# A change to a kernel

A Trainium2 kernel in raw Bass. Each change is traced through the code before it is run; then its result is given, and at the end why.

## The inputs

The reference program's inputs, by name, type and shape:

~~~text
x: float32 [32, 64, 512]
ctx_4096: float32 [32, 64, 512]
mask_1x1xSxS2_ff0: float32 [1, 1, 64, 64]
g_xattn: float32 [1]
g_ffn: float32 [1]
L0_xattn_Wq: float32 [4096, 512]
L0_xattn_Wk: float32 [1024, 512]
L0_xattn_Wv: float32 [1024, 512]
L0_xattn_Wo: float32 [512, 4096]
L0_xattn_q_norm_w: float32 [128]
L0_xattn_k_norm_w: float32 [128]
L0_ffn_gate_w: float32 [16, 512]
L0_ffn_w_gate_up: float32 [16, 256, 512]
L0_ffn_w_down: float32 [16, 512, 128]
L0_ffn_shared_w_gate_up: float32 [1024, 512]
L0_ffn_shared_w_down: float32 [512, 512]
~~~

## The kernel

This version passes the check below. Parts that the changes do not touch are left out, as marked.

~~~python
from contextlib import ExitStack
import numpy as np
import concourse.bass as bass
from concourse import mybir
F32 = mybir.dt.float32
F32R = mybir.dt.float32r
BF16 = mybir.dt.bfloat16
I32 = mybir.dt.int32
U32 = mybir.dt.uint32
ALU = mybir.AluOpType
ACT = mybir.ActivationFunctionType
AX = mybir.AxisListType.X
P = 128
B, S, D = 32, 64, 512
T = B * S
KD = D // P
H, KVH, HD = 32, 8, 128
HG = H // KVH
NT = T // P
CT = 2 * P
NC = T // CT
CB = CT // S
STEPS = KVH * NC
E, EI = 16, 128
SI = 512
NB = (2 * T + E * (P - 1)) // P
PAIRS = (NB - 3) // 2
EPS = 1e-5
LN2_GROUPS = ((0, 8), (8, 14), (14, 16))
KV_PIECES = ((0, 1024), (1024, 2048), (2048, 4096), (4096, 6144), (6144, 8192))
def build(nc, x, ctxT, wk, wv, w_att, w_shd, mask, g_x, g_f, q_w, k_w, gate, w_gu, w_dn, out):
    kbuf = nc.dram_tensor("kbuf", [STEPS, P, CT], F32, kind="Internal").ap()
    vbuf = nc.dram_tensor("vbuf", [STEPS, P, CT], F32, kind="Internal").ap()
    h2buf = nc.dram_tensor("h2buf", [T, D], F32, kind="Internal").ap()
    ybuf = nc.dram_tensor("ybuf", [NB * P, D], F32, kind="Internal").ap()
    slotbuf = nc.dram_tensor("slotbuf", [NB * P, 1], I32, kind="Internal").ap()
# ... lines 37 to 40 left out
    with ExitStack() as ctx:
        def sb(name, shape, dt=F32, stack=ctx):
            return stack.enter_context(nc.sbuf_tensor(name, shape, dt))
        def sem(name):
            return ctx.enter_context(nc.semaphore(name))
        ident = sb("ident", [P, P])
# ... lines 47 to 66 left out
        with ExitStack() as a:
            W = [[sb(f"w{p}{'hl'[q]}", [P, 4096], F32R, a) for q in range(2)] for p in range(2)]
# ... lines 69 to 153 left out
        PS = [ctx.enter_context(nc.psum_tensor(f"ps{q}", [P, 512], F32)) for q in range(8)]
# ... lines 155 to 165 left out
        w0_in, w_hi, w_lo, acc_zero = sem("w0_in"), sem("w_hi"), sem("w_lo"), sem("acc_zero")
        wr_in, kt_in, vt_in = sem("wr_in"), sem("kt_in"), sem("vt_in")
        q_done, q_copy, q_sq, ss_done, q_var, q_rt = (
            sem("q_done"), sem("q_copy"), sem("q_sq"), sem("ss_done"), sem("q_var"), sem("q_rt"))
# ... lines 170 to 172 left out
        ss_turned, v_split, pT_hi = sem("ss_turned"), sem("v_split"), sem("pT_hi")
        pT_done, pT_evac, pv_done, a_hi, a_lo, o_done, acc_done = (
            sem("pT_done"), sem("pT_evac"), sem("pv_done"), sem("a_hi"), sem("a_lo"), sem("o_done"),
            sem("acc_done"))
# ... lines 177 to 201 left out
        def _(sp):
# ... lines 203 to 205 left out
            for z, (c0, c1) in enumerate(KV_PIECES):
                if z == 3:
                    sp.dma_start(xt[0][:], x[0]).then_inc(x_in, 16)
                src = (wk, wv)[c0 // 4096][:, c0 % 4096:c0 % 4096 + c1 - c0]
                sp.dma_start(accf[:, c0:c1], src).then_inc(kvw_in[z], 16)
            sp.dma_start(qkw[:, 0:1], q_w).then_inc(setup_in, 16)
            sp.dma_start(qkw[:, 1:2], k_w).then_inc(setup_in, 16)
# ... lines 213 to 240 left out
            sp.dma_start(graw[:], gate).then_inc(g_in, 16)
            def next_loads(i, x_tiles=None):
                sp.wait_ge(s_done, i + 1)
                sp.dma_start(kt[:].rearrange("p b t -> p (b t)"), kbuf[i + 1]).then_inc(kt_in, 16)
                sp.wait_ge(v_split, 2 * i + 2)
                sp.dma_start(vt[:].rearrange("p b t -> p (b t)"), vbuf[i + 1]).then_inc(vt_in, 16)
                if x_tiles is not None:
                    x_tiles()
                sp.wait_ge(w_hi, i + 8)
                sp.wait_ge(w_lo, i + 8)
                sp.dma_start(wraw[:], w_att[i + NC]).then_inc(wr_in, 16)
# ... lines 252 to 258 left out
                def x_tiles():
                    for q in range(2):
                        sp.wait_ge(x1_done, 2 * t + 1 + q)
                        sp.dma_start(xt3[q][:], x[2 * t + 2 + q]).then_inc(x3_in[q], 16)
# ... lines 263 to 287 left out
            def load_gate_up(c, done=wgu_in):
                sp.wait_ge(gu_done, 8 * c + 8)
                sp.dma_start(wgu[:, bass.ds(4 * c, 4), :],
                             w_gu[bass.ds(4 * c, 4)].rearrange("e p n -> p e n")).then_inc(done, 16)
# ... lines 292 to 296 left out
            def store_block(b, q):
                sp.wait_ge(ye_ok, b + 3)
                sp.dma_start(y_t[b], ye[q][:]).then_inc(y_st[q], 16)
# ... lines 300 to 310 left out
        def _(pool):
            pool.memset(mhalf[:], -0.5).then_inc(pool_const, 1)
            pool.memset(ident[:], 0.0).then_inc(ident_ok, 1)
            pool.wait_ge(ident_ok, 1)
            pool.affine_select(out=ident[:], in_=ident[:], compare_op=ALU.not_equal, fill=1.0, base=0,
# ... lines 316 to 335 left out
            pool.wait_ge(kvw_lo, len(KV_PIECES))
            pool.memset(accf[:, 4096:8192], 0.0).then_inc(acc_zero, 1)
            pool.wait_ge(hT_lo, NT)
            pool.wait_ge(v_stored, 16 * NT + 16)
            pool.wait_ge(k_stored, 16 * NT + 16)
            pool.memset(ones32[:], 1.0).then_inc(acc_zero, 1)
            for t in (ah, al):
                pool.memset(t[:, 1].rearrange("p h b s -> p (h b s)").bitcast(F32), 0.0).then_inc(acc_zero, 1)
            def inverse_root(j):
                pool.wait_ge(q_var, j + 1)
                pool.tensor_tensor(qr[:], qv[:], mhalf[:, 0:8], ALU.pow).then_inc(q_rt, 1)
            def split_v(j):
                pool.wait_ge(vt_in, 16 * j + 16)
                pool.wait_ge(pv_done, 2 * j + 2)
                pool.sem_inc(pool_mark, 1)
                pool.tensor_copy(vhl[0][:], vt[:]).then_inc(v_split, 1)
                pool.wait_ge(v_split, 2 * j + 1)
                pool.tensor_tensor(vhl[1][:], vt[:], vhl[0][:], ALU.subtract).then_inc(v_split, 1)
# ... lines 354 to 356 left out
            pool.wait_ge(w_lo, 8)
            pool.memset(accf[:, 0:4096], 0.0).then_inc(acc_zero, 1)
            with pool.Fori(1, STEPS) as j:
                inverse_root(j)
# ... lines 361 to 364 left out
            pool.wait_ge(shd_hi, 1)
            pool.wait_ge(o_done, 2 * STEPS + 1)
            pool.tensor_tensor(W[1][0][:, 2048:4096], draw[:], W[1][0][:, 0:2048], ALU.subtract).then_inc(shd_lo, 1)
            pool.wait_ge(slot_ok, 1)
            pool.wait_ge(zero_st, 16)
            for s in range(2):
                for n in range(NT):
                    pool.indirect_dma_start(slotbuf, bass.IndirectOffsetOnAxis(sli[:, s, n:n + 1], 0),
                                            tok[:, n:n + 1], None).then_inc(scat, 16)
            pool.wait_ge(sidx_ok, 1)
            for q in range(4):
                pool.wait_ge(h2_stored[q], 16 * (NT // 4) + 16)
            def gather_block(b, q):
                pool.wait_ge(xgT_done, b + 1)
                pool.tensor_copy(icur[q][:], sidx[:, bass.ds(b, 1)]).then_inc(ic_ok, 1)
                pool.wait_ge(ic_ok, b + 1)
                pool.sem_inc(pool_mark, 1)
                pool.indirect_dma_start(xg[q][:], None, h2buf,
                                        bass.IndirectOffsetOnAxis(icur[q][:, 0:1], 0)).then_inc(xg_in[q], 16)
# ... lines 384 to 395 left out
        def group_of(n):
            return 1 + sum(n >= n1 for n0, n1 in LN2_GROUPS)
        def h2_ready(n):
            if n < 4:
                return h2_done, n + 1
            return (h2_done, 5 + (n - 5) // 2) if n % 2 else (h2_act, 1 + (n - 4) // 2)
        def pv_view(bp, b2):
            return PS[4 + b2][:, bp * 256:(bp + 1) * 256].rearrange("p (h s) -> p h s", s=S)
        def split_product(pe, dst, l_hi, l_lo, r_hi, r_lo, first, last):
            pe.matmul(dst, l_hi, r_lo, start=first, stop=False)
            pe.matmul(dst, l_lo, r_hi, start=False, stop=False)
            return pe.matmul(dst, l_hi, r_hi, start=False, stop=last)
        @block.tensor
        def _(pe):
# ... lines 410 to 413 left out
            def kv_half(j, cp, tt):
                for k in range(KD):
                    if j == 0 and k % 2 == 0:
                        pe.wait_ge(kvw_lo, k // 2 + 1)
                    w = slice((j % 2) * 2048 + k * 512, (j % 2) * 2048 + (k + 1) * 512)
                    ts = slice(tt * P, (tt + 1) * P)
                    mm = split_product(pe, PS[j][:], c_hi[cp][:, k, ts], c_lo[cp][:, k, ts],
                                       W[j // 2][0][:, w], W[j // 2][1][:, w], k == 0, k == KD - 1)
                return mm
            with pe.Fori(0, NC // 2) as m:
                for cp in range(2):
                    for tt in range(2):
# ... lines 426 to 443 left out
                        for j in range(2):
# ... lines 445 to 448 left out
                            mm.then_inc(kT_done, 1)
            def q_head(hp, h, chunk, w):
                for k in range(KD):
                    c0 = k * 512 + (2 * hp + h) * P
                    hc = [hT[:, bass.ds(chunk, 1), x_, k, :].rearrange("p a t -> p (a t)") for x_ in range(2)]
                    mm = split_product(pe, PS[hp][:, h * CT:(h + 1) * CT], w[0][:, c0:c0 + P],
                                       w[1][:, c0:c0 + P], hc[0], hc[1], k == 0, k == KD - 1)
                return mm
            def scores(j):
                pe.wait_ge(q_copy, 2 * j + 2)
                pe.wait_ge(kt_in, 16 * j + 16)
                for hp in range(2):
                    for b in range(CB):
                        for h in range(2):
                            mm = pe.matmul(PS[3][h * S:(h + 1) * S, (CB * hp + b) * S:(CB * hp + b + 1) * S],
                                           qs[:, hp, b, h], kt[:, b, :], start=True, stop=True)
                mm.then_inc(s_done, 1)
            def q_sums(j):
                pe.wait_ge(q_sq, 2 * j + 2)
                squares = sq[:].rearrange("p a b h s -> p (a b) (h s)")
                for r in range(4):
                    rows = slice(32 * r, 32 * r + 32)
                    mm = pe.matmul(PS[2][rows, 0:256], ones32[:], squares[:, :, rows], start=True, stop=True)
                mm.then_inc(ss_done, 1)
            def project_out(bp, w_o, heads):
                for h in heads:
                    c0 = 2048 + h * 512
                    lh, ll = (t[:, bp, h].rearrange("p b s -> p (b s)") for t in (ah, al))
                    mm = split_product(pe, PS[6 + bp][:], lh, ll, w_o[0][:, c0:c0 + 512],
                                       w_o[1][:, c0:c0 + 512], h == 0, h == HG - 1)
                if heads[-1] == HG - 1:
                    mm.then_inc(o_done, 1)
            def transpose_probs(i):
                for m in range(4):
                    if m % 2 == 0:
                        pe.wait_ge(p_ready, 2 * i + 1 + m // 2)
                    src = pb[:, CB * (m // 2) + 2 * (m % 2):CB * (m // 2) + 2 * (m % 2) + 2, :]
                    mm = pe.transpose(PS[2 + m % 2][:, m // 2 * P:(m // 2 + 1) * P], src.rearrange("p b s -> p (b s)"), ident[:])
                mm.then_inc(pT_done, 1)
            def probs_v(i):
                pe.wait_ge(v_split, 2 * i + 2)
                pe.wait_ge(a_hi, 4 * i + 4)
                pe.wait_ge(a_lo, 4 * i + 4)
                for bp in range(2):
                    pe.wait_ge(pT_hi, 2 * i + 1 + bp)
                    pe.wait_ge(pT_evac, 2 * i + 1 + bp)
                    for z, (v_part, p_part) in enumerate(((0, 1), (1, 0), (0, 0))):
                        for b2 in range(2):
                            rows = slice(b2 * S, (b2 + 1) * S)
                            mm = pe.matmul(PS[4 + b2][:, bp * 256:(bp + 1) * 256], vhl[v_part][rows, bp, :],
                                           pt[p_part][rows, bp, :], start=(z == 0), stop=(z == 2))
                            if bp == 1 and z == 2:
                                mm.then_inc(pv_done, 1)
            def step(i, chunk_q, w_q, w_o, w_before, q_ready, o_ready):
                if q_ready is not None:
                    pe.wait_ge(w_lo, q_ready)
                pe.wait_ge(q_sq, 2 * i + 1)
                q_head(0, 0, chunk_q, w_q)
                q_head(0, 1, chunk_q, w_q).then_inc(q_done, 1)
                pe.wait_ge(q_sq, 2 * i + 2)
                q_head(1, 0, chunk_q, w_q)
                transpose_probs(i)
                q_head(1, 1, chunk_q, w_q).then_inc(q_done, 1)
                probs_v(i)
                scores(i + 1)
                q_sums(i + 1)
                pe.wait_ge(acc_done, 2 * i + 1)
                project_out(1, w_before, (0, 1, 2, 3))
                pe.wait_ge(w_lo, o_ready)
                pe.wait_ge(a_hi, 4 * i + 6)
                pe.wait_ge(a_lo, 4 * i + 6)
                pe.wait_ge(acc_done, 2 * i + 2)
                project_out(0, w_o, (0, 1, 2, 3))
            pe.wait_ge(w_lo, 4)
            for hp in range(2):
                q_head(hp, 0, 0, W[0])
                q_head(hp, 1, 0, W[0]).then_inc(q_done, 1)
            scores(0)
            pe.wait_ge(acc_zero, 4)
            q_sums(0)
            def group(i0, p, last=False):
                step(i0, 1, W[p], W[p], W[1 - p], None, i0 + 8)
                with pe.Fori(0, NC - 2) as t:
                    step(i0 + 1 + t, t + 2, W[p], W[p], W[p], None, i0 + 8)
                if not last:
                    step(i0 + NC - 1, 0, W[1 - p], W[p], W[p], i0 + 12, i0 + 8)
            with pe.Fori(0, KVH // 2 - 1) as gg:
                for p in range(2):
                    group(2 * NC * gg + NC * p, p)
            group(STEPS - 2 * NC, 0)
            group(STEPS - NC, 1, last=True)
            pe.wait_ge(acc_done, 2 * STEPS - 1)
            pe.wait_ge(a_hi, 4 * STEPS)
            pe.wait_ge(a_lo, 4 * STEPS)
            project_out(1, W[1], (0, 1, 2, 3))
            transpose_probs(STEPS - 1)
            probs_v(STEPS - 1)
            pe.wait_ge(a_hi, 4 * STEPS + 2)
            pe.wait_ge(a_lo, 4 * STEPS + 2)
            pe.wait_ge(acc_done, 2 * STEPS)
            project_out(0, W[1], (0, 1, 2, 3))
            pe.wait_ge(a_hi, 4 * STEPS + 4)
            pe.wait_ge(a_lo, 4 * STEPS + 4)
            pe.wait_ge(acc_done, 2 * STEPS + 1)
            project_out(1, W[1], (0, 1, 2, 3))
            pe.wait_ge(g_lo_ok, 1)
            def transpose_h2(n):
                pe.wait_ge(*h2_ready(n))
                if n >= 4:
                    pe.wait_ge(h2T_lo, n - 3)
                for k in range(KD):
                    mm = pe.transpose(PS[n % 4][:, k * P:(k + 1) * P], h2[n % 4][:, k * P:(k + 1) * P], ident[:])
                mm.then_inc(h2T_done, 1)
            for n in range(4):
                transpose_h2(n)
            for c in range(4):
                if c < 3:
                    for n in range(4 * c + 4, 4 * c + 8):
                        transpose_h2(n)
                pe.wait_ge(h2T_hi, 4 * c + 4)
                pe.wait_ge(h2T_lo, 4 * c + 4)
                if c == 2:
                    pe.wait_ge(acc_done, 2 * STEPS + 3)
                for k in range(KD):
                    for x_ in (1, 0):
                        mm = pe.matmul(PS[4 + c][:], g_hl[:, k, :], hT[:, 2 * c:2 * c + 2, x_, k, :],
                                       start=(k == 0 and x_ == 1), stop=(k == KD - 1 and x_ == 0))
                mm.then_inc(lg_done, 1)
            def gate_up(c, it, halves=(0, 1)):
                if halves[0] == 0:
                    pe.wait_ge(act_f, 4 * c + it + 1)
                for u in halves:
                    for k in range(KD):
                        c0 = k * 2 * SI + u * SI + it * P
                        mm = split_product(pe, PS[2 * (it % 2) + u][:], W[0][0][:, c0:c0 + P],
                                           W[0][1][:, c0:c0 + P], hT[:, bass.ds(2 * c, 2), 0, k, :],
                                           hT[:, bass.ds(2 * c, 2), 1, k, :], k == 0, k == KD - 1)
                    mm.then_inc(gu_done, 1)
            def down(c, it):
                pe.wait_ge(act_lo, 4 * c + it + 1)
                for tl in range(4):
                    if it == 0:
                        pe.wait_ge(sh_done, 4 * c + tl + 1)
                    c0 = it * 512
                    mm = split_product(pe, PS[4 + tl][:], W[1][1][:, c0 + tl * P:c0 + (tl + 1) * P],
                                       W[1][1][:, 2048 + c0 + tl * P:2048 + c0 + (tl + 1) * P],
                                       W[1][0][:, c0:c0 + 512], W[1][0][:, 2048 + c0:2048 + c0 + 512],
                                       it == 0, it == 3)
                    if it == 3:
                        mm.then_inc(dn_done, 1)
            def shared(c):
                for it in range(3):
                    gate_up(c, it)
                down(c, 0)
                gate_up(c, 3)
                for it in range(1, 4):
                    down(c, it)
# ... lines 606 to 633 left out
            pe.wait_ge(sh_done, 16)
            pe.transpose(PS[7][:, 0:NB], srowf[:], ident[0:NB, 0:NB]).then_inc(srowT, 1)
            gate_up(3, 1)
            gate_up(3, 2)
            def expert_T(b, q):
                pe.wait_ge(xg_in[q], 8 * (b - q) + 16)
                for k in range(KD):
                    mm = pe.transpose(PS[q][:, k * P:(k + 1) * P], xg[q][:, k * P:(k + 1) * P], ident[:])
                mm.then_inc(xgT_done, 1)
            def expert_gate_up(b, q, e, ks):
                for k in ks:
                    mm = pe.matmul(PS[2 + q][:, 0:2 * EI], xgT[q][:, k, :],
                                   wgu[:, bass.ds(e, 1), k * 2 * EI:(k + 1) * 2 * EI].rearrange("p a n -> p (a n)"),
                                   start=(k == 0), stop=(k == KD - 1))
                if ks[-1] == KD - 1:
                    mm.then_inc(eg_done, 1)
            def expert_of(b, early=False):
                e = pe.value_load(ebi[0:1, bass.ds(b, 1)], min_val=0, max_val=E - 1)
                if early:
                    return e, pe.value_load(ebw[0:1, bass.ds(b, 1)], min_val=16, max_val=32)
                return e
            def expert_down(b, q):
                e = expert_of(b)
                pe.wait_ge(eT_evac, b + 1)
                pe.wait_ge(ye_ok, b + 1)
                pe.matmul(PS[5 + q][:], acteT[:], wdn[:, bass.ds(e, 1), :].rearrange("p a n -> p (a n)"),
                          start=True, stop=True).then_inc(ed_done, 1)
# ... lines 661 to 673 left out
            def expert_step(b, q, early=False):
# ... lines 675 to 682 left out
                pe.wait_ge(e_act, b + 1)
                pe.transpose(PS[4][:, 0:P], acte[:], ident[:]).then_inc(eT_done, 1)
                expert_gate_up(b + 1, 1 - q, e, (2, 3))
                expert_down(b, q)
# ... lines 687 to 694 left out
            pe.wait_ge(e_act, NB)
            pe.transpose(PS[4][:, 0:P], acte[:], ident[:]).then_inc(eT_done, 1)
            expert_down(NB - 1, 0)
            pe.wait_ge(ye_ok, NB + 2)
# ... lines 699 to 703 left out
        def _(act):
# ... lines 705 to 707 left out
            act.wait_ge(ctx_in, 16)
            act.copy(c_hi[0][:], craw[:]).then_inc(ctx_hi, 1)
            for z, (c0, c1) in enumerate(KV_PIECES):
                act.wait_ge(kvw_in[z], 16)
                act.copy(W[c0 // 4096][0][:, c0 % 4096:c0 % 4096 + c1 - c0], accf[:, c0:c1]).then_inc(kvw_hi, 1)
            act.wait_ge(setup_in, 96)
            act.activation(tg[:], gcol[:], ACT.Tanh).then_inc(const_act, 1)
            act.wait_ge(const_dve, 1)
            def split_first(slices):
                for z in slices:
                    act.copy(W[0][0][:, z * 512:(z + 1) * 512], accf[:, z * 512:(z + 1) * 512]).then_inc(w_hi, 1)
            def kv_tile(c, n, cp, tt, n_last=False):
                if tt == 1:
                    act.wait_ge(ctx_in, 16 * c + 32)
                    act.copy(c_hi[1 - cp][:], craw[:]).then_inc(ctx_hi, 1)
                for j in range(2):
                    act.wait_ge(k_done, 2 * n + 1 + j)
# ... lines 725 to 731 left out
                for j in range(2):
                    act.wait_ge(v_done, 2 * n + 1 + j)
                    act.copy(vo[:, j * 512:(j + 1) * 512], PS[2 + j][:]).then_inc(v_evac, 1)
                act.wait_ge(hT_done, n + 1)
                act.copy(hT[:, bass.ds(c, 1), 0, :, tt * P:(tt + 1) * P].rearrange("p a k t -> p (a k) t"),
# ... lines 737 to 752 left out
            def q_out(hp, j):
                act.wait_ge(q_done, 2 * j + 1 + hp)
                act.copy(qs[:, hp], q_view(hp)).then_inc(q_copy, 1)
            def squares(hp, j):
                act.wait_ge(ss_done, j + 1)
                act.activation(sq[:, hp], q_view(hp), ACT.Square).then_inc(q_sq, 1)
            def exps(j):
                for hp in range(2):
                    act.wait_ge(s_sub, 2 * j + 1 + hp)
                    act.activation(pb[:, CB * hp:CB * hp + CB, :], pb[:, CB * hp:CB * hp + CB, :], ACT.Exp).then_inc(
                        s_exp, 1)
            for hp in range(2):
                q_out(hp, 0)
                squares(hp, 0)
            split_first(range(4, 8))
            exps(0)
            def probs_hi(i):
                act.wait_ge(pT_done, i + 1)
                for bp in range(2):
                    act.copy(pt[0][:, bp, :], PS[2 + bp][:, 0:HG * S]).then_inc(pT_hi, 1)
            def a_hi_tile(i, bp):
                if bp == 1:
                    act.wait_ge(o_done, 2 * i + 1)
                    act.wait_ge(a_lo, 4 * i + 6)
                for b2 in range(2):
                    act.wait_ge(pv_done, 2 * i + 3 + b2)
                    act.copy(ah[:, bp, :, b2, :], pv_view(bp, b2)).then_inc(a_hi, 1)
            def split_slice(i, w, sl):
                act.wait_ge(wr_in, 16 * i + 16)
                act.copy(w[0][:, bass.ds(sl * 512, 512)] if not isinstance(sl, int) else
                         w[0][:, sl * 512:(sl + 1) * 512], wraw[:]).then_inc(w_hi, 1)
            def act_step(i, w, sl):
                act.wait_ge(s_done, i + 1)
                q_out(0, i + 1)
                squares(0, i + 1)
                probs_hi(i)
                q_out(1, i + 1)
                squares(1, i + 1)
                a_hi_tile(i, 0)
                a_hi_tile(i, 1)
                split_slice(i, w, sl)
                exps(i + 1)
            with act.Fori(0, KVH // 2 - 1) as gg:
                for p in range(2):
                    i0 = 2 * NC * gg + NC * p
                    with act.Fori(0, NC) as t:
                        act_step(i0 + t, W[1 - p], t)
            act.wait_ge(g_in, 16)
            act.wait_ge(const_dve, 2)
            act.copy(g_hl[:, :, 0:E], graw[:].rearrange("p (k e) -> p k e", k=KD)).then_inc(g_hi_ok, 1)
            for p in range(2):
                i0 = STEPS - 2 * NC + NC * p
# ... lines 805 to 810 left out
            act.wait_ge(shd_in, 16)
            act.copy(W[1][0][:, 0:2048], draw[:]).then_inc(shd_hi, 1)
            for n in range(NT):
                act.wait_ge(h2T_done, n + 1)
# ... lines 815 to 822 left out
            for c in range(4):
                act.wait_ge(lg_done, c + 1)
                act.copy(lgT[:, c * 512:(c + 1) * 512], PS[4 + c][0:E, :]).then_inc(lg_evac, 1)
                act.copy(lgT2[:, c * 512:(c + 1) * 512], PS[4 + c][2 * E:3 * E, :]).then_inc(lg_evac, 1)
            def xT_out(b, q):
                act.wait_ge(xgT_done, b + 3)
                act.copy(xgT[q][:].rearrange("p k t -> p (k t)"), PS[q][:]).then_inc(xgT_evac, 1)
            def silu_split(c, first=False):
                for it in range(4):
# ... lines 832 to 840 left out
                    act.wait_ge(act_f, 4 * c + it + 3)
                    act.copy(W[1][1][:, it * 512:(it + 1) * 512], aft[0][:]).then_inc(act_hi, 1)
            silu_split(0, first=True)
            with act.Fori(1, 3) as c:
                silu_split(c)
            silu_split(3)
            def silu(b, q):
                act.wait_ge(eg_done, b + 1)
                act.activation(sge[:], PS[2 + q][:, 0:EI], ACT.Silu).then_inc(e_sil, 1)
            xT_out(1, 1)
            silu(0, 0)
            def act_block(b, q):
                if not isinstance(b, int) or b + 2 < NB:
                    act.wait_ge(eg_done, b + 1)
                    xT_out(b + 2, q)
                act.wait_ge(e_act, b + 1)
                silu(b + 1, 1 - q)
# ... lines 858 to 863 left out
        def _(dve):
# ... lines 865 to 879 left out
            def rest_first(slices):
                for z in slices:
                    dve.wait_ge(w_hi, z + 1)
                    cs = slice(z * 512, (z + 1) * 512)
                    dve.tensor_tensor(W[0][1][:, cs], accf[:, cs], W[0][0][:, cs], ALU.subtract).then_inc(w_lo, 1)
            def kv_tile(c, n, cp, tt, n_last=False):
# ... lines 886 to 890 left out
                dve.wait_ge(ln_mv, n + 1)
                dve.tensor_scalar(ve1[:], mv1[:, 1:2], EPS, None, ALU.add).then_inc(ln_var, 1)
                if tt == 1:
                    dve.wait_ge(ctx_hi, c + 2)
# ... lines 895 to 922 left out
            for n in range(NT - 4, NT):
                kv_tile(n // 2, n, n // 2 % 2, n % 2, n_last=(n == NT - 1))
            def add_out(count, bp, tile):
                dve.wait_ge(o_done, count)
                dst = accf[:, bass.ds(tile * D, D)] if not isinstance(tile, int) else \
                    accf[:, tile * D:(tile + 1) * D]
                dve.tensor_tensor(dst, PS[6 + bp][:], dst, ALU.add).then_inc(acc_done, 1)
            def a_rest(i, bp):
                for b2 in range(2):
                    dve.wait_ge(a_hi, 4 * i + 5 + 2 * bp + b2)
                    dve.tensor_tensor(al[:, bp, :, b2, :], pv_view(bp, b2), ah[:, bp, :, b2, :],
                                      ALU.subtract).then_inc(a_lo, 1)
            def softmax(j, *meanwhile):
                per_row = lambda t: t[:].unsqueeze(2).to_broadcast([P, 8, S])
                dve.wait_ge(ss_done, j + 2)
                dve.transpose(sst[:].rearrange("p b r -> p (b r)"), PS[2][:, 0:256]).then_inc(ss_turned, 1)
                dve.wait_ge(ss_turned, j + 1)
                dve.tensor_scalar(qv[:], sst[:, :, 0], HD * EPS, None, ALU.add).then_inc(q_var, 1)
                half = lambda t, hp: t[:, CB * hp:CB * hp + CB, :]
                half_row = lambda t, hp: t[:, CB * hp:CB * hp + CB].unsqueeze(2).to_broadcast([P, CB, S])
                if meanwhile:
                    meanwhile[0]()
                dve.wait_ge(q_rt, j + 1)
                dve.wait_ge(s_done, j + 1)
                dve.tensor_tensor(pb[:], PS[3][:].rearrange("p (b s) -> p b s", s=S), per_row(qr),
                                  ALU.mult).then_inc(s_scaled, 1)
                dve.wait_ge(s_scaled, j + 1)
                dve.tensor_tensor(pb[:], pb[:], maskb[:].unsqueeze(1).to_broadcast([P, 8, S]),
                                  ALU.add).then_inc(s_masked, 1)
                dve.wait_ge(s_masked, j + 1)
                dve.tensor_reduce(mx[:], pb[:], AX, ALU.max).then_inc(s_max, 1)
                dve.wait_ge(s_max, j + 1)
                for hp in range(2):
                    dve.tensor_tensor(half(pb, hp), half(pb, hp), half_row(mx, hp), ALU.subtract).then_inc(s_sub, 1)
                if meanwhile:
                    meanwhile[1]()
                dve.wait_ge(s_exp, 2 * j + 2)
                dve.tensor_reduce(sm[:], pb[:], AX, ALU.add).then_inc(s_sum, 1)
                dve.wait_ge(s_sum, j + 1)
                dve.reciprocal(rc[:], sm[:]).then_inc(s_rcp, 1)
                dve.wait_ge(s_rcp, j + 1)
                for hp in range(2):
                    dve.tensor_tensor(half(pb, hp), half(pb, hp), half_row(rc, hp), ALU.mult).then_inc(p_ready, 1)
            def probs_lo(i):
                for bp in range(2):
                    dve.wait_ge(pT_hi, 2 * i + 1 + bp)
                    dve.tensor_tensor(pt[1][:, bp, :], PS[2 + bp][:, 0:HG * S], pt[0][:, bp, :],
                                      ALU.subtract).then_inc(pT_evac, 1)
            def slice_lo(i, w, sl):
                dve.wait_ge(w_hi, i + 9)
                ws = bass.ds(sl * 512, 512) if not isinstance(sl, int) else slice(sl * 512, (sl + 1) * 512)
                dve.tensor_tensor(w[1][:, ws], wraw[:], w[0][:, ws], ALU.subtract).then_inc(w_lo, 1)
            def residual(n, b):
                row = acc[:, n, :] if isinstance(n, int) else acc[:, bass.ds(n, 1), :].rearrange("p a d -> p (a d)")
                st = st3[:, n, :] if isinstance(n, int) else st3[:, bass.ds(n, 1), :].rearrange("p a d -> p (a d)")
                dve.wait_ge(x3_in[b], 8 * (n - b) + 16)
                dve.scalar_tensor_tensor(out=row, in0=row, scalar=tg[:, 0:1], in1=xt3[b][:],
                                         op0=ALU.mult, op1=ALU.add).then_inc(x1_done, 1)
                dve.wait_ge(x1_done, n + 1)
                dve.bn_stats(st, row).then_inc(st_done, 1)
            def dve_step(i, w, sl, tile, tile_before, complete=(None, None)):
                probs_lo(i)
                if complete[0] is not None:
                    residual(complete[0], 1)
                a_rest(i, 0)
                if complete[1] is not None:
                    residual(complete[1], 0)
                def while_root():
                    add_out(2 * i + 1, 1, tile_before)
                    a_rest(i, 1)
                softmax(i + 1, while_root, lambda: add_out(2 * i + 2, 0, tile))
                slice_lo(i, w, sl)
            dve.wait_ge(v_stored, 16 * NT + 16)
            dve.wait_ge(k_stored, 16 * NT + 16)
            softmax(0, lambda: rest_first(range(4, 8)), lambda: None)
            dve.wait_ge(pool_const, 10)
            dve.tensor_copy(trib[:], tri[:]).then_inc(tri_ok, 1)
            dve.memset(g_hl[:].rearrange("p k e -> p (k e)").bitcast(F32), 0.0).then_inc(const_dve, 1)
            dve.wait_ge(acc_zero, 5)
            def group(i0, p):
                dve_step(i0, W[1 - p], 0, 0, NT - 1)
                with dve.Fori(0, NC - 2) as t:
                    dve_step(i0 + 1 + t, W[1 - p], t + 1, 2 * t + 2, 2 * t + 1)
                dve_step(i0 + NC - 1, W[1 - p], NC - 1, NT - 2, NT - 3)
            with dve.Fori(0, KVH // 2 - 1) as gg:
                for p in range(2):
                    group(2 * NC * gg + NC * p, p)
            dve.wait_ge(g_hi_ok, 1)
            dve.wait_ge(const_dve, 2)
            dve.tensor_tensor(g_hl[:, :, 2 * E:3 * E], graw[:].rearrange("p (k e) -> p k e", k=KD), g_hl[:, :, 0:E],
                              ALU.subtract).then_inc(g_lo_ok, 1)
            group(STEPS - 2 * NC, 0)
            i0 = STEPS - NC
            dve_step(i0, W[0], 0, 0, NT - 1)
            dve.wait_ge(const_act, 1)
            dve_step(i0 + 1, W[0], 1, 2, 1, (None, 0))
            with dve.Fori(0, NC - 3) as t:
                dve_step(i0 + 2 + t, W[0], t + 2, 2 * t + 4, 2 * t + 3, (2 * t + 1, 2 * t + 2))
            def statistics(z):
                n0, n1 = LN2_GROUPS[z]
                for n in range(n0, n1):
                    dve.wait_ge(st_done, n + 1)
                    dve.bn_aggr(mv3[:, n, :], st3[:, n, :]).then_inc(mv_done, 1)
                dve.wait_ge(mv_done, n1)
                dve.tensor_scalar(ve3[:, n0:n1], mv3[:, n0:n1, 1], EPS, None, ALU.add).then_inc(var3, 1)
            def normalise(n):
                dve.wait_ge(rt3, group_of(n))
                if n >= 4:
                    dve.wait_ge(h2_stored[n % 4], 16 * (n // 4) + 16)
                dve.tensor_scalar(h2[n % 4][:], acc[:, n, :], mv3[:, n, 0:1], rs3[:, n:n + 1], ALU.subtract,
                                  ALU.mult).then_inc(h2_done, 1)
            def shift(z):
                ts = slice(*LN2_GROUPS[z])
                dve.wait_ge(rt3, z + 1)
                dve.scalar_tensor_tensor(out=nb3[:, ts], in0=mv3[:, ts, 0], scalar=-1.0, in1=rs3[:, ts],
                                         op0=ALU.mult, op1=ALU.mult).then_inc(nb_ok, 1)
            def h2T_rest(n):
                dve.wait_ge(h2T_hi, n + 1)
                part = [hT[:, n // 2, x_, :, (n % 2) * P:(n % 2 + 1) * P] for x_ in range(2)]
                dve.tensor_tensor(part[1], PS[n % 4][:].rearrange("p (k t) -> p k t", k=KD), part[0],
                                  ALU.subtract).then_inc(h2T_lo, 1)
            i = STEPS - 1
            add_out(2 * i + 1, 1, 13)
            probs_lo(i)
            statistics(0)
            a_rest(i, 0)
            a_rest(i, 1)
            residual(11, 1)
            residual(12, 0)
            for n in range(4):
                normalise(n)
            shift(0)
            dve.wait_ge(acc_done, 2 * i + 3)
            residual(13, 1)
            statistics(1)
            slice_lo(i, W[0], NC - 1)
            add_out(2 * i + 2, 0, 14)
            dve.wait_ge(acc_done, 2 * i + 4)
            residual(14, 0)
            add_out(2 * i + 3, 1, 15)
            shift(1)
            for n in range(4):
                h2T_rest(n)
                if n % 2:
                    normalise(n + 4)
            dve.wait_ge(acc_done, 2 * i + 5)
            residual(15, 1)
            statistics(2)
            for n in range(4, NT):
                h2T_rest(n)
                if n % 2 and n + 4 < NT:
                    normalise(n + 4)
                if n == 6:
                    shift(2)
            def shared_in(c, it):
                dve.wait_ge(sil, 4 * c + it + 1)
                dve.wait_ge(gu_done, 8 * c + 2 * it + 2)
                if not (isinstance(c, int) and c == 0 and it == 0):
                    dve.wait_ge(act_lo, 4 * c + it)
                dve.tensor_tensor(aft[0][:], PS[2 * (it % 2) + 1][:], sgt[0][:], ALU.mult).then_inc(act_f, 1)
                dve.wait_ge(act_f, 4 * c + it + 3)
                dve.wait_ge(act_hi, 4 * c + it + 1)
                dve.tensor_tensor(W[1][1][:, 2048 + it * 512:2048 + (it + 1) * 512], aft[0][:],
                                  W[1][1][:, it * 512:(it + 1) * 512], ALU.subtract).then_inc(act_lo, 1)
            def shared_out(c):
                for tl in range(4):
                    dve.wait_ge(dn_done, 4 * c + tl + 1)
                    n = 4 * c + tl
                    dst = accf[:, n * D:(n + 1) * D] if isinstance(n, int) else accf[:, bass.ds(n * D, D)]
                    dve.scalar_tensor_tensor(out=dst, in0=PS[4 + tl][:], scalar=tg[:, 1:2], in1=dst,
                                             op0=ALU.mult, op1=ALU.add).then_inc(sh_done, 1)
            def shared(c):
                for it in range(4):
                    shared_in(c, it)
                shared_out(c)
            links = [0]
            def link(ins):
                links[0] += 1
                ins.then_inc(rt_dve, 1)
                dve.wait_ge(rt_dve, links[0])
# ... lines 1103 to 1133 left out
            dve.tensor_copy(ra[:].rearrange("p n e -> p (n e)"), PS[5][:, 0:NT * E]).then_inc(rank_out, 1)
            dve.tensor_scalar(stb[:], PS[6][:, 0:E], 1.0 / P, None, ALU.mult).then_inc(rank_out, 1)
            shared_in(0, 2)
            dve.wait_ge(rank_out, 2)
# ... lines 1138 to 1167 left out
            def gated(b, q):
                dve.wait_ge(e_sil, b + 1)
                dve.tensor_tensor(acte[:], PS[2 + q][:, EI:2 * EI], sge[:], ALU.mult).then_inc(e_act, 1)
            gated(0, 0)
            def dve_block(b, q):
                dve.wait_ge(eT_done, b + 1)
                dve.tensor_copy(acteT[:], PS[4][:, 0:P]).then_inc(eT_evac, 1)
                if not isinstance(b, int) or b + 1 < NB:
                    gated(b + 1, 1 - q)
                dve.wait_ge(ed_done, b + 1)
                dve.wait_ge(y_st[q], 8 * (b - q) + 16)
                dve.tensor_copy(ye[q][:], PS[5 + q][:]).then_inc(ye_ok, 1)
# ... lines 1180 to 1202 left out
def kernel(**inputs):
# ... lines 1204 to 1207 left out
    pt = np.ascontiguousarray
    def by_k(w):
        return w.reshape(w.shape[0], KD, P).transpose(2, 1, 0)
    def halves(w):
        return pt(by_k(w).reshape(P, KD, 2, 512).transpose(0, 2, 1, 3).reshape(P, 4096))
# ... lines 1213 to 1234 left out
    aps = {k: nc.dram_tensor(f"in_{k}", v.shape, mybir.dt.from_np(v.dtype), kind="ExternalInput").ap()
           for k, v in arrays.items()}
    out = nc.dram_tensor("out_0", (NT, P, D), F32, kind="ExternalOutput").ap()
# ... lines 1238 to 1241 left out
~~~

## The check

Each version is built for the chip and then run in the instruction-level simulator with its race detector on. The run must end, and the outputs must be finite and agree with the reference within bounds. A version can fail by a data race, a semaphore race, a deadlock, NaN or inf, wrong values, a read of memory that it has not written, or a refusal by the build. The simulator fills memory that was never written with NaN and refuses most reads of bytes that still belong to an earlier tile.

## Change 1, to the kernel above

~~~diff
--- before.py
+++ after.py
@@ -340,7 +340,7 @@
             pool.wait_ge(k_stored, 16 * NT + 16)
             pool.memset(ones32[:], 1.0).then_inc(acc_zero, 1)
             for t in (ah, al):
-                pool.memset(t[:, 1].rearrange("p h b s -> p (h b s)").bitcast(F32), 0.0).then_inc(acc_zero, 1)
+                pool.memset(t[:].rearrange("p a h b s -> p (a h b s)").bitcast(F32), 0.0).then_inc(acc_zero, 1)
             def inverse_root(j):
                 pool.wait_ge(q_var, j + 1)
                 pool.tensor_tensor(qr[:], qv[:], mhalf[:, 0:8], ALU.pow).then_inc(q_rt, 1)
@@ -483,7 +483,8 @@
                     if m % 2 == 0:
                         pe.wait_ge(p_ready, 2 * i + 1 + m // 2)
                     src = pb[:, CB * (m // 2) + 2 * (m % 2):CB * (m // 2) + 2 * (m % 2) + 2, :]
-                    mm = pe.transpose(PS[2 + m % 2][:, m // 2 * P:(m // 2 + 1) * P], src.rearrange("p b s -> p (b s)"), ident[:])
+                    c0 = m % 2 * HG * S + m // 2 * P
+                    mm = pe.transpose(PS[0][:, c0:c0 + P], src.rearrange("p b s -> p (b s)"), ident[:])
                 mm.then_inc(pT_done, 1)
             def probs_v(i):
                 pe.wait_ge(v_split, 2 * i + 2)
@@ -499,7 +500,12 @@
                                            pt[p_part][rows, bp, :], start=(z == 0), stop=(z == 2))
                             if bp == 1 and z == 2:
                                 mm.then_inc(pv_done, 1)
-            def step(i, chunk_q, w_q, w_o, w_before, q_ready, o_ready):
+            def project_tile(i, bp, w_o):
+                pe.wait_ge(a_hi, 4 * i + 6 + 2 * bp)
+                pe.wait_ge(a_lo, 4 * i + 6 + 2 * bp)
+                pe.wait_ge(acc_done, 2 * i + 3 + bp)
+                project_out(bp, w_o, (0, 1, 2, 3))
+            def step(i, chunk_q, w_q, w_o, q_ready, o_ready):
                 if q_ready is not None:
                     pe.wait_ge(w_lo, q_ready)
                 pe.wait_ge(q_sq, 2 * i + 1)
@@ -507,18 +513,15 @@
                 q_head(0, 1, chunk_q, w_q).then_inc(q_done, 1)
                 pe.wait_ge(q_sq, 2 * i + 2)
                 q_head(1, 0, chunk_q, w_q)
+                q_head(1, 1, chunk_q, w_q).then_inc(q_done, 1)
+                pe.wait_ge(q_sq, 2 * i + 3)
                 transpose_probs(i)
-                q_head(1, 1, chunk_q, w_q).then_inc(q_done, 1)
-                probs_v(i)
                 scores(i + 1)
                 q_sums(i + 1)
-                pe.wait_ge(acc_done, 2 * i + 1)
-                project_out(1, w_before, (0, 1, 2, 3))
                 pe.wait_ge(w_lo, o_ready)
-                pe.wait_ge(a_hi, 4 * i + 6)
-                pe.wait_ge(a_lo, 4 * i + 6)
-                pe.wait_ge(acc_done, 2 * i + 2)
-                project_out(0, w_o, (0, 1, 2, 3))
+                for bp in range(2):
+                    project_tile(i - 1, bp, w_o)
+                probs_v(i)
             pe.wait_ge(w_lo, 4)
             for hp in range(2):
                 q_head(hp, 0, 0, W[0])
@@ -527,30 +530,22 @@
             pe.wait_ge(acc_zero, 4)
             q_sums(0)
             def group(i0, p, last=False):
-                step(i0, 1, W[p], W[p], W[1 - p], None, i0 + 8)
+                step(i0, 1, W[p], W[1 - p], None, i0 + 8)
                 with pe.Fori(0, NC - 2) as t:
-                    step(i0 + 1 + t, t + 2, W[p], W[p], W[p], None, i0 + 8)
+                    step(i0 + 1 + t, t + 2, W[p], W[p], None, i0 + 8)
                 if not last:
-                    step(i0 + NC - 1, 0, W[1 - p], W[p], W[p], i0 + 12, i0 + 8)
+                    step(i0 + NC - 1, 0, W[1 - p], W[p], i0 + 12, i0 + 8)
             with pe.Fori(0, KVH // 2 - 1) as gg:
                 for p in range(2):
                     group(2 * NC * gg + NC * p, p)
             group(STEPS - 2 * NC, 0)
             group(STEPS - NC, 1, last=True)
-            pe.wait_ge(acc_done, 2 * STEPS - 1)
-            pe.wait_ge(a_hi, 4 * STEPS)
-            pe.wait_ge(a_lo, 4 * STEPS)
-            project_out(1, W[1], (0, 1, 2, 3))
+            project_tile(STEPS - 2, 0, W[1])
             transpose_probs(STEPS - 1)
+            project_tile(STEPS - 2, 1, W[1])
             probs_v(STEPS - 1)
-            pe.wait_ge(a_hi, 4 * STEPS + 2)
-            pe.wait_ge(a_lo, 4 * STEPS + 2)
-            pe.wait_ge(acc_done, 2 * STEPS)
-            project_out(0, W[1], (0, 1, 2, 3))
-            pe.wait_ge(a_hi, 4 * STEPS + 4)
-            pe.wait_ge(a_lo, 4 * STEPS + 4)
-            pe.wait_ge(acc_done, 2 * STEPS + 1)
-            project_out(1, W[1], (0, 1, 2, 3))
+            project_tile(STEPS - 1, 0, W[1])
+            project_tile(STEPS - 1, 1, W[1])
             pe.wait_ge(g_lo_ok, 1)
             def transpose_h2(n):
                 pe.wait_ge(*h2_ready(n))
@@ -568,7 +563,7 @@
                 pe.wait_ge(h2T_hi, 4 * c + 4)
                 pe.wait_ge(h2T_lo, 4 * c + 4)
                 if c == 2:
-                    pe.wait_ge(acc_done, 2 * STEPS + 3)
+                    pe.wait_ge(acc_done, 2 * STEPS + 4)
                 for k in range(KD):
                     for x_ in (1, 0):
                         mm = pe.matmul(PS[4 + c][:], g_hl[:, k, :], hT[:, 2 * c:2 * c + 2, x_, k, :],
@@ -769,11 +764,9 @@
             def probs_hi(i):
                 act.wait_ge(pT_done, i + 1)
                 for bp in range(2):
-                    act.copy(pt[0][:, bp, :], PS[2 + bp][:, 0:HG * S]).then_inc(pT_hi, 1)
+                    act.copy(pt[0][:, bp, :], PS[0][:, bp * HG * S:(bp + 1) * HG * S]).then_inc(pT_hi, 1)
             def a_hi_tile(i, bp):
-                if bp == 1:
-                    act.wait_ge(o_done, 2 * i + 1)
-                    act.wait_ge(a_lo, 4 * i + 6)
+                act.wait_ge(o_done, 2 * i + 1 + bp)
                 for b2 in range(2):
                     act.wait_ge(pv_done, 2 * i + 3 + b2)
                     act.copy(ah[:, bp, :, b2, :], pv_view(bp, b2)).then_inc(a_hi, 1)
@@ -785,13 +778,13 @@
                 act.wait_ge(s_done, i + 1)
                 q_out(0, i + 1)
                 squares(0, i + 1)
-                probs_hi(i)
                 q_out(1, i + 1)
                 squares(1, i + 1)
+                probs_hi(i)
+                split_slice(i, w, sl)
+                exps(i + 1)
                 a_hi_tile(i, 0)
                 a_hi_tile(i, 1)
-                split_slice(i, w, sl)
-                exps(i + 1)
             with act.Fori(0, KVH // 2 - 1) as gg:
                 for p in range(2):
                     i0 = 2 * NC * gg + NC * p
@@ -964,9 +957,9 @@
                 for hp in range(2):
                     dve.tensor_tensor(half(pb, hp), half(pb, hp), half_row(rc, hp), ALU.mult).then_inc(p_ready, 1)
             def probs_lo(i):
+                dve.wait_ge(pT_hi, 2 * i + 2)
                 for bp in range(2):
-                    dve.wait_ge(pT_hi, 2 * i + 1 + bp)
-                    dve.tensor_tensor(pt[1][:, bp, :], PS[2 + bp][:, 0:HG * S], pt[0][:, bp, :],
+                    dve.tensor_tensor(pt[1][:, bp, :], PS[0][:, bp * HG * S:(bp + 1) * HG * S], pt[0][:, bp, :],
                                       ALU.subtract).then_inc(pT_evac, 1)
             def slice_lo(i, w, sl):
                 dve.wait_ge(w_hi, i + 9)
@@ -980,18 +973,16 @@
                                          op0=ALU.mult, op1=ALU.add).then_inc(x1_done, 1)
                 dve.wait_ge(x1_done, n + 1)
                 dve.bn_stats(st, row).then_inc(st_done, 1)
-            def dve_step(i, w, sl, tile, tile_before, complete=(None, None)):
-                probs_lo(i)
-                if complete[0] is not None:
-                    residual(complete[0], 1)
+            def dve_step(i, w, sl, tile, complete=None):
+                softmax(i + 1, lambda: probs_lo(i), lambda: add_out(2 * i + 1, 0, tile))
+                slice_lo(i, w, sl)
+                add_out(2 * i + 2, 1, tile + 1)
                 a_rest(i, 0)
-                if complete[1] is not None:
-                    residual(complete[1], 0)
-                def while_root():
-                    add_out(2 * i + 1, 1, tile_before)
-                    a_rest(i, 1)
-                softmax(i + 1, while_root, lambda: add_out(2 * i + 2, 0, tile))
-                slice_lo(i, w, sl)
+                a_rest(i, 1)
+                if complete is not None:
+                    dve.wait_ge(acc_done, 2 * i + 4)
+                    for q in range(2):
+                        residual(complete + q, q)
             dve.wait_ge(v_stored, 16 * NT + 16)
             dve.wait_ge(k_stored, 16 * NT + 16)
             softmax(0, lambda: rest_first(range(4, 8)), lambda: None)
@@ -1000,10 +991,9 @@
             dve.memset(g_hl[:].rearrange("p k e -> p (k e)").bitcast(F32), 0.0).then_inc(const_dve, 1)
             dve.wait_ge(acc_zero, 5)
             def group(i0, p):
-                dve_step(i0, W[1 - p], 0, 0, NT - 1)
-                with dve.Fori(0, NC - 2) as t:
-                    dve_step(i0 + 1 + t, W[1 - p], t + 1, 2 * t + 2, 2 * t + 1)
-                dve_step(i0 + NC - 1, W[1 - p], NC - 1, NT - 2, NT - 3)
+                dve_step(i0, W[1 - p], 0, NT - 2)
+                with dve.Fori(0, NC - 1) as t:
+                    dve_step(i0 + 1 + t, W[1 - p], t + 1, 2 * t)
             with dve.Fori(0, KVH // 2 - 1) as gg:
                 for p in range(2):
                     group(2 * NC * gg + NC * p, p)
@@ -1013,11 +1003,10 @@
                               ALU.subtract).then_inc(g_lo_ok, 1)
             group(STEPS - 2 * NC, 0)
             i0 = STEPS - NC
-            dve_step(i0, W[0], 0, 0, NT - 1)
+            dve_step(i0, W[0], 0, NT - 2)
             dve.wait_ge(const_act, 1)
-            dve_step(i0 + 1, W[0], 1, 2, 1, (None, 0))
-            with dve.Fori(0, NC - 3) as t:
-                dve_step(i0 + 2 + t, W[0], t + 2, 2 * t + 4, 2 * t + 3, (2 * t + 1, 2 * t + 2))
+            with dve.Fori(0, NC - 2) as t:
+                dve_step(i0 + 1 + t, W[0], t + 1, 2 * t, 2 * t)
             def statistics(z):
                 n0, n1 = LN2_GROUPS[z]
                 for n in range(n0, n1):
@@ -1042,30 +1031,33 @@
                 dve.tensor_tensor(part[1], PS[n % 4][:].rearrange("p (k t) -> p k t", k=KD), part[0],
                                   ALU.subtract).then_inc(h2T_lo, 1)
             i = STEPS - 1
-            add_out(2 * i + 1, 1, 13)
+            statistics(0)
+            add_out(2 * i + 1, 0, 12)
             probs_lo(i)
-            statistics(0)
+            for n in range(2):
+                normalise(n)
+            dve.wait_ge(acc_done, 2 * i + 3)
+            residual(12, 0)
+            add_out(2 * i + 2, 1, 13)
             a_rest(i, 0)
             a_rest(i, 1)
-            residual(11, 1)
-            residual(12, 0)
-            for n in range(4):
+            for n in range(2, 4):
                 normalise(n)
             shift(0)
-            dve.wait_ge(acc_done, 2 * i + 3)
+            dve.wait_ge(acc_done, 2 * i + 4)
             residual(13, 1)
             statistics(1)
             slice_lo(i, W[0], NC - 1)
-            add_out(2 * i + 2, 0, 14)
-            dve.wait_ge(acc_done, 2 * i + 4)
+            add_out(2 * i + 3, 0, 14)
+            dve.wait_ge(acc_done, 2 * i + 5)
             residual(14, 0)
-            add_out(2 * i + 3, 1, 15)
             shift(1)
+            add_out(2 * i + 4, 1, 15)
             for n in range(4):
                 h2T_rest(n)
                 if n % 2:
                     normalise(n + 4)
-            dve.wait_ge(acc_done, 2 * i + 5)
+            dve.wait_ge(acc_done, 2 * i + 6)
             residual(15, 1)
             statistics(2)
             for n in range(4, NT):
~~~

### Trace

1. Hunks in order.
 - Pool memset: `ah`, `al` cleared whole instead of `[:, 1]`; `acc_zero` count unchanged.
 - `transpose_probs`: four blocks now go to `PS[0]`, columns 0 to 511, instead of `PS[2]`/`PS[3]`.
 - New `project_tile`; `step` loses `w_before`, projects tile i-1, and runs `probs_v(i)` last.
 - PE `group` and tail: new weight arguments; four tail projections instead of three.
 - Logits: `acc_done` wait 2·STEPS+3 becomes +4.
 - ACT: `probs_hi` reads `PS[0]`; `a_hi_tile` waits `o_done` 2i+1+bp and loses the `a_lo` 4i+6 wait; `act_step` is reordered.
 - DVE: `probs_lo` takes one wait; `dve_step`, `group`, residuals and tail are reordered.

2. Memset. `t[:]` flattens four contiguous free axes, is bitcast to F32 and stays in SBUF, which is legal for GpSimd. `pe.wait_ge(acc_zero, 4)` comes before step 0, so `project_tile(-1, bp)` reads zeros. `W[1]` then still holds the wv split, which is finite, so the product is zero.

3. Starting counts. The initial increments are not printed. The old waits fix them: `a_rest(0, 0)` waits `a_hi` 5, so `a_hi` starts at 4, and `a_lo` likewise. `acc_done` starts at 2, because old step 1 needed 3 after one add. `ss_done` starts at 1 and `pv_done` at 2. `o_done` starts at 0.

4. PE waits. Step 0: `project_tile(-1, 0)` needs `a_hi` 2 and `acc_done` 1; bp 1 needs 4 and 2. All hold at the start. Step 1: bp 0 needs `acc_done` 3, given by `add_out(1, 0, ...)`; bp 1 needs 4, given by `add_out(2, 1, ...)`. Step i gives `o_done` 2i+1 and 2i+2, matching `add_out(2 * i + 1, 0, tile)` and `add_out(2 * i + 2, 1, tile + 1)`. Tiles: step i0 adds to 14 and 15, then t=0 adds to 0 and 1, up to 12 and 13 at t=6. That is the shift by one step.

5. `PS[0]` reuse. Does a transpose overwrite q head data still being read? `pe.wait_ge(q_sq, 2 * i + 3)` follows `squares(0, i+1)`, and ACT's queue is in order after `q_out(0, i+1)`. The next `q_head(0, 0)` follows `probs_v(i)`, which waits `pT_evac` 2i+2, so both `PS[0]` reads are over. ACT and DVE do not share the bank at once, since DVE waits `pT_hi` 2i+2, after both ACT copies.

6. Deadlock. In step i, `scores(i+1)` and `q_sums(i+1)` come before the projections. DVE `softmax(i+1)` therefore starts, runs `probs_lo(i)` and later meets `add_out`. PE's projections need only `a_rest(i-1)` and adds from `dve_step(i-1)`. ACT does `split_slice` and `exps(i+1)` before `a_hi_tile(i, 0)`, and `s_sub` does not depend on those tiles. No cycle is visible.

7. Weights. Step i0 reads output slices 4 to 7 of `W[1-p]`. ACT overwrites slice 4 only in `act_step(i0 + 4)`, which begins after `scores(i0 + 4)`, issued in step i0+3. PE matmuls complete in program order, so those reads are over. `w_lo` i0+8 covers the current group's output slices.

8. Removed wait in `a_hi_tile`. Two duties need checking.
 - WAR on `ah[:, 1]`: `a_rest(i-1, 1)` ends at `a_lo` 4i+4. `project_tile(i-1, 1)` waits for exactly that, and `o_done` 2i+2 follows it. Closed.
 - Banks: `pv_view(bp, b2)` is `PS[4 + b2]` for both bp values. ACT's copies go PS4, PS5, PS4, PS5. DVE's `a_rest(i, 0)` starts on PS4 once `a_hi` reaches 4i+5, and on PS5 at 4i+6.

9. Is ACT's third copy (PS4, bp 1) ordered with DVE's first read (PS4, bp 0)? ACT now waits `o_done` 2i+2, which PE gives before `probs_v(i)`, and `pv_done`, also earlier than ACT's first copy. Neither follows DVE's read. At i=0, DVE may begin PS4 at `a_hi` 5 while ACT copies PS5 and then goes on to PS4. The removed `a_lo` 4i+6 separated them. The Trainium skill on PSUM says two engines on one bank and quadrant at once collide, reads against reads included. Both span 128 partitions. This exposure recurs in every step; overlap depends on timing.

10. Tail counts. PE runs STEPS-1 steps, giving `o_done` 2·STEPS-2, then four tail projections bring 2·STEPS+2. The old tail ended at 2·STEPS+1. Final `acc_done` is 2·STEPS+4, so the logits wait was raised to match before PS6 and PS7 are reused. PS4 and PS5 are free by `a_lo` 4·STEPS+4 inside the last `project_tile`.

11. Who else waits on the last `o_done`? Pool: `pool.wait_ge(o_done, 2 * STEPS + 1)`, then it writes `W[1][0][:, 2048:4096]`. That wait is unchanged. The value 2·STEPS+1 now comes from `project_tile(STEPS - 1, 0, W[1])`. Next on PE is `project_tile(STEPS - 1, 1, W[1])`, whose `project_out` reads `w_o[0][:, c0:c0 + 512]` with c0 = 2048 to 3584: the same bytes.

12. Could something else hold Pool back? `shd_hi` comes from ACT after `shd_in`; the load of `draw` is left out. An unchanged wait there cannot name `o_done` 2·STEPS+2 or `acc_done` 2·STEPS+4 and have worked before. It cannot hang on `residual(15, 1)` either: DVE reaches that only after `h2T_rest(0..3)`, which needs ACT past `shd_hi`. PE's last projection waits `acc_done` 2·STEPS+2 and `a_lo` 4·STEPS+4, neither coming from Pool. Nothing printed orders Pool's write after those matmul reads.

13. Residuals. `complete` 2t and 2t+1 run to 10 and 11 at t=5; the tail does 12 to 15. `acc_done` 2i+4 follows that step's second add. Slots n and b keep their parity. These counts agree.

14. Weighing. The riskiest counts, layouts and PS0 reuse hold. Two orderings are lost: ACT against DVE on PS4/PS5 in every step, met first, and Pool's write of `W[1][0][:, 2048:4096]` against the final projection, which rests on a stale count. A hang or a build refusal is not indicated. The forecast is a data race, with the bank conflict likely earliest.

Verdict before the run: it fails with a data race (chance of passing: 4 in 100).

### Result

The version failed with a data race.

~~~text
PsumBankConflict: PSUM bank conflict (core 0): DVE READ(ps4) and the earlier Activation READ(ps4) both use PSUM bank 4, partitions 0-31, and nothing orders them: the earlier instruction is Activation instruction #153 and engine DVE is only synchronized with Activation instructions through #151.
Prior Instruction I-4900 : ACT TensorCopy wait:S[pv_done]>=R[Activation_tmp_4888] out=[dt.float32r@ah_set+512:[[1024, 128], [128, 4], [1, 64]]] in=[dt.float32@ps4_set+256:[[512, 128], [1, 256]]]  update:S[a_hi]++1
Current Instruction I-5720 : DVE TensorTensor wait:S[a_hi]>=R[DVE_tmp_5717] out=[dt.float32r@al_set:[[1024, 128], [128, 4], [1, 64]]] in=[dt.float32@ps4_set:[[512, 128], [1, 256]], dt.float32r@ah_set:[[1024, 128], [128, 4], [1, 64]]] op=AluOpType.subtract  update:S[a_lo]++1
~~~

## Trying a fix

Step 9 found this: ACT #153 is the `a_hi_tile` copy at ps4+256; DVE's `a_rest` read at ps4 is synchronized only through #151. The repair must restore `a_lo` 4i+6 before `bp` 1. Step 11's stale Pool count becomes 2·STEPS+2.

~~~diff
--- before.py
+++ after.py
@@ -364,5 +364,5 @@
                 pool.tensor_tensor(rs3[:, n0:n1], ve3[:, n0:n1], mhalf[:, 0:n1 - n0], ALU.pow).then_inc(rt3, 1)
             pool.wait_ge(shd_hi, 1)
-            pool.wait_ge(o_done, 2 * STEPS + 1)
+            pool.wait_ge(o_done, 2 * STEPS + 2)
             pool.tensor_tensor(W[1][0][:, 2048:4096], draw[:], W[1][0][:, 0:2048], ALU.subtract).then_inc(shd_lo, 1)
             pool.wait_ge(slot_ok, 1)
@@ -768,4 +768,6 @@
             def a_hi_tile(i, bp):
                 act.wait_ge(o_done, 2 * i + 1 + bp)
+                if bp == 1:
+                    act.wait_ge(a_lo, 4 * i + 6)
                 for b2 in range(2):
                     act.wait_ge(pv_done, 2 * i + 3 + b2)
~~~

PE's final projection brings `o_done` to 2·STEPS+2 and needs `acc_done` 2·STEPS+2 and `a_lo` 4·STEPS+4, neither from the waiting Pool write. Left-out tail lines of ACT and Pool, reordered against DVE's earlier `normalise`, are the main remaining risk, and a second race could have been hidden. Chance of passing: 83 in 100.

The patched version passed the check.

The run confirms that the restored `a_lo` wait orders the reported pair without deadlock in the check; the patched version was not run on a chip. It cures the bank conflict by undoing one deletion, and gives up ACT's `bp` 1 copies overlapping DVE's `bp` 0 subtractions. Exactly that wait was not a must: by the same counts, `a_lo` 4i+5+b2 before each `bp` 1 copy would order each bank too, which no run tried. The Pool count is not proven: "stale" rests on left-out lines, and no run tested that hunk alone.

## Why change 1 failed

The rule, from the message and from the Trainium skill on PSUM, is that two engines must be ordered per bank and quadrant, reads against reads included, even at disjoint columns. In the passing kernel the `a_lo` wait in `a_hi_tile` kept ACT's second pair of copies behind both of DVE's `bp` 0 subtractions. A chip is exposed whenever the reads overlap; the skill measured mostly wrong reader data and status 1004.

The trace in hindsight. Step 9 decided it: it names the reported pair and the removed wait that had separated them.

Step 14's "Two orderings are lost" is supported by a run for one only. The failing run reported the bank conflict and nothing about Pool's write, and the patched version changed the Pool count in the same try. The `o_done` total of 2·STEPS+2 is correct, but it does not show that the write was unordered. Step 12 looked only behind `shd_hi`; left-out lines also precede that wait on Pool's own queue, and a wait there could supply the order. The fix's first context line is one of these: it reads `ve3`, whose last group DVE writes only after the add that waits `o_done` 2·STEPS+2. If that line runs for all three groups there, behind DVE's writes, the old count raced with nothing. Which it is stays open.

The patched version's pass also settles, for the check, the deadlock, count, weight and PS0 doubts of steps 4 to 7, 10 and 13.

To carry over. When a change deletes a wait between two engines' passes over the same PSUM banks, list each engine's bank order and check every later access of one, read or write, against every access of the other to the same bank and quadrant. Before calling a stale count a second race, look for earlier waits on the waiting engine's own queue, in left-out lines too.
